# A change to a kernel

A Trainium2 kernel in raw Bass. Each change is traced through the code before it is run; then its result is given, and at the end why.

## The inputs

From the reference program:

~~~python
kernel_name = 'mk_adj_preln_d1_adj_r2_481446'
_drawn_inputs = setup_inputs
def setup_inputs(seed: int=0):
    np.random.seed(seed)
    _w = jnp.asarray
    def _rec_inputs():
        import jax
        import jax.numpy as jnp
        _gk = jax.random.key(seed)
        x = 7.22e-05 + 1 * jax.random.normal(jax.random.fold_in(_gk, 1), (64, 128, 1024), jnp.float32)
        _a = jax.random.bernoulli(jax.random.fold_in(_gk, 2), 0.125, (128, 128))
        _a = jnp.logical_or(_a, jnp.swapaxes(_a, -1, -2))
        _a = jnp.logical_or(_a, jnp.eye(128, dtype=bool))
        _af = _a.astype(jnp.float32)
        _af = _af * jax.random.uniform(jax.random.fold_in(_gk, 3), (128, 128), jnp.float32, 0.05, 0.27663)
        adj = _af
        return (x, adj)
    x, adj = _rec_inputs()
    def _L0_gnn_setup():
        import jax, jax.numpy as jnp
        import numpy as np
        N, B, T = (1024, 16, 128)
        key = jax.random.key(seed)
        k1, k2, k3, k4 = jax.random.split(key, 4)
        x = jax.random.normal(k1, (B, T, N), dtype=jnp.float32)
        weight = jax.random.normal(k2, (T, T), dtype=jnp.float32) * (1.0 / np.sqrt(T))
        bias = jax.random.normal(k3, (T,), dtype=jnp.float32) * 0.01
        u = jax.random.uniform(k4, (N * N, 2), dtype=jnp.float32, minval=1e-06, maxval=1.0 - 1e-06)
        gumbel = -jnp.log(-jnp.log(u))
        return {'x': x, 'weight': weight, 'bias': bias, 'gumbel': gumbel}
    _L0_gnn_all = _L0_gnn_setup()
    _L0_gnn_in = {k: v for k, v in _L0_gnn_all.items() if k in ('bias', 'gumbel')}
    del _L0_gnn_all
    return {'x': x, 'adj': adj, 'L0_gnn_bias': _L0_gnn_in['bias'], 'L0_gnn_gumbel': _L0_gnn_in['gumbel']}
def setup_inputs(seed=0):
    import zlib
    import numpy as np
    out = dict(_drawn_inputs(seed))
    spreads = {}
    factors = {'L0_gnn_bias': 8.0, 'L0_gnn_gumbel': 3.781}
    for name, (base, spread) in spreads.items():
        noise = np.random.default_rng([zlib.crc32(name.encode()), seed]).standard_normal(out[name].shape)
        drawn = base * np.exp(spread * noise) if base else spread * noise
        out[name] = jnp.asarray(drawn.astype(out[name].dtype))
    for name, factor in factors.items():
        out[name] = (out[name] * factor).astype(out[name].dtype)
    return out
~~~

## The kernel

This version passes the check below. Lines that stand in the diff are not repeated here, as marked.

~~~python
from contextlib import ExitStack
import concourse.bass as bass
from concourse import mybir
ALU = mybir.AluOpType
ACT = mybir.ActivationFunctionType
F32 = mybir.dt.float32
# ... lines 7 to 18 stand in the diff
    S = N // P
    H = N // 2
    G = 4
    RING = 4
    STEPS = B // G // RING
    CHUNKS_STEP = S // STEPS
    XB = 4
    assert T == P and B % (G * RING) == 0 and S % STEPS == 0 and CHUNKS_STEP == 2 and B % XB == 0
    x_btn = x.rearrange("b t n -> t b n")
    out_btn = out.rearrange("b t n -> t b n")
    gumbel_rows = gumbel.rearrange("(c p n) k -> p c n k", p=P, n=N)
    bias_col = bias.rearrange("(t a) -> t a", a=1)
    with ExitStack() as ctx:
        top = [16512]
        def place(offset, name, shape, dtype):
            return nc.alloc_sbuf_tensor_at(name, shape, dtype, offset=offset)
        def region(size):
            start = top[0]
            top[0] += size
            return start
        def keep(name, shape, dtype=F32):
            size = 1
            for s in shape[1:]:
                size *= s
            return place(region(-(-size * (2 if dtype in (BF16, F16) else 4) // 32) * 32), name, shape, dtype)
        def sem(name):
            return ctx.enter_context(nc.semaphore(name))
        ROW = 4 * N
# ... lines 47 to 69 stand in the diff
        col_a = keep("col_a", [P, S])
        col_b = keep("col_b", [P, S])
# ... lines 72 to 77 stand in the diff
        self_common = keep("self_common", [P, S])
        all_common = keep("all_common", [P, S])
        max_common = keep("max_common", [P, 1])
        inv_max = keep("inv_max", [P, 1])
        a = region(RING * G * ROW)
        x1 = place(a, "x1", [P, RING, G, N], F32)
        W_hi = place(a, "W_hi", [P, S, N], F32R)
        W_lo = place(a + S * ROW, "W_lo", [P, S, N], F32R)
        b_ = region(S * ROW)
        noise = place(b_, "noise", [P, S, N], F32)
        y = place(b_, "y", [P, N], F32)
# ... lines 89 to 109 stand in the diff
        ps = ctx.enter_context(nc.psum_tensor("ps", [P, 4, N], F32))
        SUM, COLS, ROWS, Y = 0, 1, 2, 3
        consts_ready = sem("consts_ready")
        consts_zero = sem("consts_zero")
# ... lines 114 to 131 stand in the diff
        sumsq_done = sem("sumsq_done")
        col_v_ready = sem("col_v_ready")
        col_sqrt_ready = sem("col_sqrt_ready")
        col_step = sem("col_step")
        diag_ready = sem("diag_ready")
        row_done = sem("row_done")
        feats_ready = sem("feats_ready")
# ... lines 139 to 154 stand in the diff
        x2_in = [sem(f"x2_in{k}") for k in range(XB)]
        h_ready = sem("h_ready")
        h_hi_ready = sem("h_hi_ready")
        h_lo_ready = sem("h_lo_ready")
        y_done = sem("y_done")
        y_ready = sem("y_ready")
        y_hi_ready = sem("y_hi_ready")
        y_lo_ready = sem("y_lo_ready")
        agg_done = sem("agg_done")
        scaled_ready = sem("scaled_ready")
        result_ready = sem("result_ready")
        result_stored = [sem(f"result_stored{k}") for k in range(2)]
        def rows(t):
            return t.rearrange("p (c n) -> p c n", n=P)
# ... lines 169 to 192 stand in the diff
                sp.wait_ge(result_ready, b + 1)
                sp.dma_start(out_btn[:, ds(b, 1), :], result[:, parity:parity + 1]).then_inc(result_stored[parity], 16)
            with sp.Fori(0, B // XB - 1) as i:
                b = i * XB
                for k in range(XB):
                    store(b + k, k % 2)
                    sp.dma_start(x2[:, k:k + 1], x_btn[:, ds(b + k + XB, 1), :]).then_inc(x2_in[k], 16)
            for k in range(XB):
                store(B - XB + k, k % 2)
            for k in range(2):
                sp.wait_ge(result_stored[k], 16 * (B // 2 + 1))
        @block.gpsimd
        def _(pool):
            pool.memset(ident[:], 0.0).then_inc(consts_zero, 1)
            pool.memset(ones[:], 1.0).then_inc(consts_ready, 1)
            pool.memset(zeros[:], 0.0).then_inc(consts_ready, 1)
            pool.wait_ge(consts_zero, 1)
            pool.affine_select(out=ident[:], in_=ident[:], compare_op=ALU.not_equal, fill=1.0, base=0,
# ... lines 211 to 242 stand in the diff
            with pool.Fori(0, B // XB - 1) as i:
                b = i * XB + 3
                for k in range(XB):
                    low_h(b + k + 1)
                    low_y(b + k, (3 + k) % 2)
# ... lines 248 to 287 stand in the diff
                act.copy(h_hi[:], h[:]).then_inc(h_hi_ready, 1)
            def high_y(b, parity):
                act.wait_ge(y_ready, b + 1)
# ... lines 291 to 304 stand in the diff
                    high_h(b, k, i)
                    high_y(b - 1, (k + 1) % 2)
            high_y(B - 1, (B - 1) % 2)
        @block.vector
        def _(dve):
            def refine(v, root, inv, tmp, out_, sem_, n0):
                dve.reciprocal(inv, root).then_inc(sem_, 1)
                dve.wait_ge(sem_, n0 + 1)
                dve.tensor_tensor(tmp[0], inv, inv, ALU.mult).then_inc(sem_, 1)
                dve.wait_ge(sem_, n0 + 2)
                dve.tensor_tensor(tmp[1], tmp[0], v, ALU.mult).then_inc(sem_, 1)
                dve.wait_ge(sem_, n0 + 3)
                dve.tensor_scalar(tmp[2], tmp[1], -0.5, 1.5, ALU.mult, ALU.add).then_inc(sem_, 1)
# ... lines 318 to 348 stand in the diff
            dve.wait_ge(avg_ready, 1)
            dve.tensor_tensor(feats[:], avg[:], ps[:, ROWS], ALU.mult).then_inc(feats_ready, 1)
            dve.wait_ge(noise_made, S)
            for s in range(S):
# ... lines 353 to 389 stand in the diff
                if not (isinstance(b, int) and b == 0):
                    dve.wait_ge(y_hi_ready, b)
                    dve.wait_ge(y_lo_ready, b)
# ... lines 393 to 399 stand in the diff
                                         in1=x2[:, slot], op0=ALU.add, op1=ALU.add).then_inc(result_ready, 1)
# ... lines 401 to 409 stand in the diff
                    b = i * XB + k
                    scale_y(b)
                    finish(b - 1, (k + 1) % 2, (k - 1) % XB, 16 * (i * 2 + (k - 1) // 2 + 1))
# ... lines 413 to 431 stand in the diff
                mm = pe.matmul(ps[:, COLS, s:s + 1], avg_sq[:, s * P:s * P + P], ones[:, 0:1], start=True, stop=True)
            mm.then_inc(sumsq_done, 1)
            def spread_diag(n):
                pe.wait_ge(diag_ready, n)
                for half in range(2):
                    mm = pe.matmul(ps[:, ROWS, half * H:half * H + H], ones[:],
                                   diag[:, half * (S // 2):(half + 1) * (S // 2), :], start=True, stop=True)
                mm.then_inc(row_done, 1)
            spread_diag(1)
            pe.wait_ge(feats_ready, 1)
            for s in range(S):
                if s >= 2:
                    pe.wait_ge(adj_ready, s - 1)
                for half in range(2):
                    mm = pe.matmul(ps[:, s % 2, half * H:half * H + H], feats[:, s * P:s * P + P],
                                   feats[:, half * H:half * H + H], start=True, stop=True)
                mm.then_inc(sim_done, 1)
# ... lines 449 to 472 stand in the diff
                                       nmask[:, c, half * H:half * H + H], start=(c == 0), stop=(c == S - 1))
                mm.then_inc(common_done, 1)
            def project(b):
                pe.wait_ge(h_hi_ready, b + 1)
                pe.wait_ge(h_lo_ready, b + 1)
                if not (isinstance(b, int) and b == 0):
                    pe.wait_ge(y_ready, b)
                for s in range(S):
                    node = slice(s * P, s * P + P)
                    pe.matmul(ps[:, Y, node], h_hi[:, node], w_hi[:], start=True, stop=False)
# ... lines 483 to 517 stand in the diff
                    project(b + k + 1)
                    aggregate(b + k, (1 + k) % 2)
            aggregate(B - 1, (B - 1) % 2)
_INS = ['x', 'adj', 'L0_gnn_bias', 'L0_gnn_gumbel']
_OUTS = [((64, 128, 1024), 'float32')]
def kernel(**inputs):
    import numpy as _np
    import concourse.bacc as _bacc
    from concourse import mybir as _mybir
    from concourse.bass_utils import run_bass_kernel_spmd as _run
    nc = _bacc.Bacc("TRN2", target_bir_lowering=False, num_devices=1)
    arrays, args = {}, []
    for name in _INS:
        a = _np.ascontiguousarray(inputs[name])
        arrays[f"in_{name}_dram"] = a
        args.append(nc.dram_tensor(f"in_{name}_dram", a.shape, _mybir.dt.from_np(a.dtype), kind="ExternalInput").ap())
    for i, (shape, dtype) in enumerate(_OUTS):
        dt = _mybir.dt.from_np(_np.dtype(dtype))
        args.append(nc.dram_tensor(f"out_{i}_dram", shape, dt, kind="ExternalOutput").ap())
    gnn_program(nc, *args)
    r = _run(nc, [arrays], core_ids=[0])
    got = tuple(r.results[0][f"out_{i}_dram"] for i in range(len(_OUTS)))
    return got[0]
~~~

## The check

Each version is built for the chip and then run in the instruction-level simulator with its race detector on. The run must end, and the outputs must be finite and agree with the reference within bounds. A version can fail by a data race, a semaphore race, a deadlock, NaN or inf, wrong values, a read of memory that it has not written, or a refusal by the build. The simulator fills memory that was never written with NaN and refuses most reads of bytes that still belong to an earlier tile.

## Change 1, to the kernel above

~~~diff
--- before.py
+++ after.py
@@ -7,12 +7,17 @@
 F32R = mybir.dt.float32r
 BF16 = mybir.dt.bfloat16
 F16 = mybir.dt.float16
+I32 = mybir.dt.int32
 AX_X = mybir.AxisListType.X
 RMAX = bass.bass_isa.ReduceOp.max
 ds = bass.ds
 EPS = 1e-5
 NORM_MIN = 1e-12
 DEG_MIN = 1e-6
+H_SCALE = 1024.0
+W_TOP = 2.0 ** 14
+W_MIN = 1e-30
+EXPONENT = 0x7F800000
 def gnn_program(nc, x, weight, bias, gumbel, out):
     B, T, N = x.shape
     P = 128
@@ -47,23 +52,30 @@
         ident = keep("ident", [P, P])
         ident_bf = keep("ident_bf", [P, P], BF16)
         ones = keep("ones", [P, P])
-        ones_r = keep("ones_r", [P, 2], F32R)
         zeros = keep("zeros", [P, H])
         w_in = keep("w_in", [P, P])
-        w_hi = keep("w_hi", [P, P], F32R)
-        w_lo = keep("w_lo", [P, P], F32R)
+        w_cols = keep("w_cols", [P, P])
+        w_hi = keep("w_hi", [P, P], F16)
+        w_lo = keep("w_lo", [P, P], F16)
+        w_max = keep("w_max", [P, 1])
+        w_pow = keep("w_pow", [P, 1])
+        w_pow_inv = keep("w_pow_inv", [P, 1])
+        unscale = keep("unscale", [P, 1])
         bias_sb = keep("bias_sb", [P, 1])
-        halves = keep("halves", [P, G, 2, 6])
-        mean_var = keep("mean_var", [P, G, 2])
+        halves = keep("halves", [P, 2, G, 2, 6])
+        mean_var = keep("mean_var", [P, 2, G, 2])
+        waiting = keep("waiting", [P, 1])
+        c_eps, c_neg, c_half, c_three = (keep(f"c_{n}", [P, G]) for n in ("eps", "neg", "half", "three"))
         var_eps = keep("var_eps", [P, G])
-        waiting = keep("waiting", [P, 1])
+        var_half = keep("var_half", [P, G])
+        neg_mean = keep("neg_mean", [P, G])
         stdev = keep("stdev", [P, G])
         inv0 = keep("inv0", [P, G])
         newton_a = keep("newton_a", [P, G])
         newton_b = keep("newton_b", [P, G])
         newton_c = keep("newton_c", [P, G])
-        rstd = keep("rstd", [P, B])
-        shift = keep("shift", [P, B])
+        affine = keep("affine", [P, 2, 2, G])
+        norms = keep("norms", [P, B // G, 2, G])
         col_v = keep("col_v", [P, S])
         col_sqrt = keep("col_sqrt", [P, S])
         col_inv = keep("col_inv", [P, S])
@@ -72,6 +84,7 @@
         col_c = keep("col_c", [P, S])
         inv_norm = keep("inv_norm", [P, S])
         degree = keep("degree", [P, S])
+        degree_n = keep("degree_n", [P, S])
         has_edge = keep("has_edge", [P, S])
         dinv = keep("dinv", [P, S])
         dinv_out = keep("dinv_out", [P, S])
@@ -89,21 +102,25 @@
         y_hi = place(b_ + ROW, "y_hi", [P, 2, N], F32R)
         y_lo = place(b_ + 3 * ROW, "y_lo", [P, 2, N], F32R)
         scaled = place(b_ + 5 * ROW, "scaled", [P, 2, N], F32)
+        adj_t = place(b_ + 4 * ROW, "adj_t", [P, S, N], BF16)
         c_ = region(4 * ROW)
         pairs = place(c_, "pairs", [P, 2, N, 2], F32)
         square = place(c_, "square", [P, 2, N], F32)
-        edges_common = place(c_ + 2 * ROW, "edges_common", [P, 2, N], F16)
+        weights = place(c_ + 2 * ROW, "weights", [P, 2, N], F32)
         adj = place(region(S * N * 2), "adj", [P, S, N], BF16)
         nmask = place(region(S * N * 2), "nmask", [P, S, N], BF16)
         x2 = place(region(XB * ROW), "x2", [P, XB, N], F32)
-        h = place(region(ROW), "h", [P, N], F32)
-        h_hi = place(region(ROW), "h_hi", [P, N], F32R)
-        h_lo = place(region(ROW), "h_lo", [P, N], F32R)
+        hs = region(ROW)
+        share = place(hs, "share", [P, N], F32)
+        h = place(hs, "h", [P, N], F32)
+        h_hi = place(region(ROW // 2), "h_hi", [P, N], F16)
+        h_lo = place(region(ROW // 2), "h_lo", [P, N], F16)
         g_ = region(4 * ROW)
         avg = place(g_, "avg", [P, N], F32)
         avg_sq = place(g_ + ROW, "avg_sq", [P, N], F32)
         feats = place(g_ + 2 * ROW, "feats", [P, N], F32)
         result = place(g_, "result", [P, 2, N], F32)
+        products = place(g_ + 2 * ROW, "products", [P, N], F32)
         dinv_row = place(g_ + 2 * ROW, "dinv_row", [P, N], F32)
         diag = place(g_ + 3 * ROW, "diag", [P, S, P], F32)
         assert top[0] <= nc.sbuf_usable_end
@@ -114,18 +131,24 @@
         params_in = sem("params_in")
         w_hi_ready = sem("w_hi_ready")
         w_lo_ready = sem("w_lo_ready")
-        ones_r_ready = sem("ones_r_ready")
-        x1_in = [sem(f"x1_in{k}") for k in range(RING)]
+        w_turned = sem("w_turned")
+        w_pow_step = sem("w_pow_step")
+        w_cols_ready = sem("w_cols_ready")
+        share_zero = sem("share_zero")
+        x1_in = [[sem(f"x1_in{k}_{pair}") for pair in range(2)] for k in range(RING)]
         pairs_in = [sem(f"pairs_in{k}") for k in range(2)]
         noise_made = sem("noise_made")
         halves_ready = sem("halves_ready")
         mean_var_ready = sem("mean_var_ready")
         var_eps_ready = sem("var_eps_ready")
         stdev_ready = sem("stdev_ready")
+        inv0_ready = sem("inv0_ready")
         newton_step = sem("newton_step")
-        norm_ready = sem("norm_ready")
+        affine_ready = sem("affine_ready")
+        norms_ready = sem("norms_ready")
         h1_ready = sem("h1_ready")
-        h1_summed = sem("h1_summed")
+        pair_summed = sem("pair_summed")
+        share_summed = sem("share_summed")
         sum_done = sem("sum_done")
         avg_ready = sem("avg_ready")
         avg_sq_ready = sem("avg_sq_ready")
@@ -139,16 +162,17 @@
         sim_done = sem("sim_done")
         adj_ready = sem("adj_ready")
         sym_done = sem("sym_done")
-        nmask_act = sem("nmask_act")
-        nmask_dve = sem("nmask_dve")
+        adj_t_ready = sem("adj_t_ready")
+        nmask_offdiag = sem("nmask_offdiag")
+        nmask_ready = sem("nmask_ready")
         common_done = sem("common_done")
         self_ready = sem("self_ready")
-        edges_all = sem("edges_all")
-        edges_ready = sem("edges_ready")
+        square_all = sem("square_all")
         square_ready = sem("square_ready")
+        degree_ready = sem("degree_ready")
+        weights_ready = sem("weights_ready")
         W_hi_ready = sem("W_hi_ready")
         W_lo_ready = sem("W_lo_ready")
-        deg_done = sem("deg_done")
         max_ready = sem("max_ready")
         dinv_ready = sem("dinv_ready")
         dinv_row_ready = sem("dinv_row_ready")
@@ -169,24 +193,27 @@
         block = ctx.enter_context(nc.Block())
         @block.sync
         def _(sp):
-            def load_group(j, k):
-                sp.dma_start(x1[:, k], x_btn[:, ds((j * RING + k) * G, G), :]).then_inc(x1_in[k], 16)
-            def load_pairs(j, k):
-                sp.dma_start(pairs[:, k], gumbel_rows[:, j * 2 + k]).then_inc(pairs_in[k], 16)
+            def load_pair(start, k, pair):
+                sp.dma_start(x1[:, k, 2 * pair:2 * pair + 2], x_btn[:, ds(start, 2), :]).then_inc(x1_in[k][pair], 16)
             for k in range(RING):
-                load_group(0, k)
+                for pair in range(2):
+                    load_pair(k * G + 2 * pair, k, pair)
                 if k == 0:
                     sp.dma_start(w_in[:], weight).then_inc(params_in, 16)
                     sp.dma_start(bias_sb[:], bias_col).then_inc(params_in, 16)
-                if k % 2:
-                    load_pairs(0, k // 2)
             with sp.Fori(1, STEPS) as j:
                 for k in range(RING):
-                    sp.wait_ge(h1_summed, (j - 1) * RING + k + 1)
-                    load_group(j, k)
-                    if k % 2:
-                        sp.wait_ge(noise_made, (j - 1) * 2 + k // 2 + 1)
-                        load_pairs(j, k // 2)
+                    g = (j - 1) * RING + k
+                    for pair in range(2):
+                        start = sp.snap((j * RING + k) * G + 2 * pair)
+                        sp.wait_ge(pair_summed, 2 * g + pair + 1)
+                        if pair == 0:
+                            sp.wait_ge(share_summed, g + 1)
+                        load_pair(start, k, pair)
+            for c in range(S):
+                if c >= 2:
+                    sp.wait_ge(noise_made, c - 1)
+                sp.dma_start(pairs[:, c % 2], gumbel_rows[:, c]).then_inc(pairs_in[c % 2], 16)
             for k in range(XB):
                 sp.dma_start(x2[:, k], x_btn[:, k]).then_inc(x2_in[k], 16)
             def store(b, parity):
@@ -211,32 +238,56 @@
                                pattern=[[-1, P]], channel_multiplier=1).then_inc(consts_ready, 1)
             pool.wait_ge(consts_ready, 3)
             pool.tensor_copy(ident_bf[:], ident[:]).then_inc(consts_ready, 1)
-            pool.wait_ge(params_in, 32)
-            pool.wait_ge(w_hi_ready, 1)
-            pool.tensor_tensor(w_lo[:], w_in[:], w_hi[:].bitcast(F32), ALU.subtract).then_inc(w_lo_ready, 1)
+            for tile, value in ((c_eps, EPS), (c_neg, -1.0), (c_half, H_SCALE / 2), (c_three, 1.5 * H_SCALE)):
+                pool.memset(tile[:], value).then_inc(consts_ready, 1)
+            pool.memset(share[:], 0.0).then_inc(share_zero, 1)
+            pool.wait_ge(consts_ready, 8)
+            pool.wait_ge(share_zero, 1)
             with pool.Fori(0, STEPS) as j:
-                for k in range(2):
-                    pool.wait_ge(pairs_in[k], 16 * (j + 1))
-                    pool.tensor_tensor(noise[:, ds(j * 2 + k, 1), :], pairs[:, k:k + 1, :, 1], pairs[:, k:k + 1, :, 0],
-                                       ALU.subtract).then_inc(noise_made, 1)
+                for k in range(RING):
+                    g = j * RING + k
+                    mean, var = (mean_var[:, k % 2, :, n] for n in range(2))
+                    scale, shift = (affine[:, k % 2, n] for n in range(2))
+                    pool.wait_ge(mean_var_ready, (g + 1) * G)
+                    pool.tensor_tensor(var_eps[:], var, c_eps[:], ALU.add).then_inc(var_eps_ready, 1)
+                    pool.tensor_tensor(neg_mean[:], mean, c_neg[:], ALU.mult).then_inc(newton_step, 1)
+                    pool.wait_ge(var_eps_ready, g + 1)
+                    pool.tensor_tensor(var_half[:], var_eps[:], c_half[:], ALU.mult).then_inc(newton_step, 1)
+                    pool.wait_ge(inv0_ready, g + 1)
+                    pool.tensor_tensor(newton_a[:], inv0[:], inv0[:], ALU.mult).then_inc(newton_step, 1)
+                    pool.wait_ge(newton_step, 6 * g + 3)
+                    pool.tensor_tensor(newton_b[:], newton_a[:], var_half[:], ALU.mult).then_inc(newton_step, 1)
+                    pool.wait_ge(newton_step, 6 * g + 4)
+                    pool.tensor_tensor(newton_c[:], c_three[:], newton_b[:], ALU.subtract).then_inc(newton_step, 1)
+                    pool.wait_ge(newton_step, 6 * g + 5)
+                    pool.tensor_tensor(scale, newton_c[:], inv0[:], ALU.mult).then_inc(newton_step, 1)
+                    pool.wait_ge(newton_step, 6 * g + 6)
+                    pool.tensor_tensor(shift, neg_mean[:], scale, ALU.mult).then_inc(affine_ready, 1)
+                    pool.wait_ge(h1_ready, g * G + 1)
+                    pool.tensor_tensor(share[:], share[:], x1[:, k, 0], ALU.add).then_inc(share_summed, 1)
+            for c in range(S):
+                pool.wait_ge(pairs_in[c % 2], 16 * (c // 2 + 1))
+                pool.tensor_tensor(noise[:, c], pairs[:, c % 2, :, 1], pairs[:, c % 2, :, 0],
+                                   ALU.subtract).then_inc(noise_made, 1)
             def low_h(b):
                 pool.wait_ge(h_hi_ready, b + 1)
                 if not (isinstance(b, int) and b == 0):
                     pool.wait_ge(y_done, b)
-                pool.tensor_tensor(h_lo[:], h[:], h_hi[:].bitcast(F32), ALU.subtract).then_inc(h_lo_ready, 1)
+                pool.tensor_tensor(h_lo[:], h[:], h_hi[:], ALU.subtract).then_inc(h_lo_ready, 1)
             def low_y(b, parity):
                 pool.wait_ge(y_hi_ready, b + 1)
                 if not (isinstance(b, int) and b < 2):
                     pool.wait_ge(agg_done, b - 1)
                 pool.tensor_tensor(y_lo[:, parity], y[:], y_hi[:, parity].bitcast(F32),
                                    ALU.subtract).then_inc(y_lo_ready, 1)
-            for s in range(S):
+            low_h(0)
+            for s in range(S):
+                if s == S - 1:
+                    pool.wait_ge(self_ready, S)
+                    pool.partition_all_reduce(all_common[:], self_common[:], P, RMAX).then_inc(max_ready, 1)
                 pool.wait_ge(W_hi_ready, s + 1)
-                pool.tensor_tensor(W_lo[:, s], square[:, s % 2], W_hi[:, s].bitcast(F32),
+                pool.tensor_tensor(W_lo[:, s], weights[:, s % 2], W_hi[:, s].bitcast(F32),
                                    ALU.subtract).then_inc(W_lo_ready, 1)
-            pool.wait_ge(self_ready, S)
-            pool.partition_all_reduce(all_common[:], self_common[:], P, RMAX).then_inc(max_ready, 1)
-            low_h(0)
             for b in range(3):
                 low_h(b + 1)
                 low_y(b, b % 2)
@@ -248,40 +299,38 @@
             low_y(B - 1, (B - 1) % 2)
         @block.scalar
         def _(act):
-            act.wait_ge(params_in, 32)
-            act.copy(w_hi[:], w_in[:]).then_inc(w_hi_ready, 1)
-            act.wait_ge(consts_ready, 1)
-            act.copy(ones_r[:], ones[:, 0:2]).then_inc(ones_r_ready, 1)
-            with act.Fori(0, STEPS) as j:
+            act.wait_ge(w_turned, 2)
+            act.copy(w_hi[:], ps[:, Y, 0:P]).then_inc(w_hi_ready, 1)
+            def stdev_of(g):
+                act.wait_ge(var_eps_ready, g + 1)
+                act.activation(stdev[:], var_eps[:], ACT.Sqrt).then_inc(stdev_ready, 1)
+            def h1(g, k, q):
+                act.activation(x1[:, k, q], x1[:, k, q], ACT.Relu, scale=affine[:, k % 2, 0, q:q + 1],
+                               bias=affine[:, k % 2, 1, q:q + 1]).then_inc(h1_ready, 1)
+            def h1_group(j, k, last=False):
+                g = j * RING + k
+                act.wait_ge(affine_ready, g + 1)
+                for q in range(G):
+                    if q == G - 1 and not last:
+                        stdev_of(g + 1)
+                    h1(g, k, q)
+            stdev_of(0)
+            with act.Fori(0, STEPS - 1) as j:
                 for k in range(RING):
-                    g = j * RING + k
-                    act.wait_ge(var_eps_ready, g + 1)
-                    act.activation(stdev[:], var_eps[:], ACT.Sqrt).then_inc(stdev_ready, 1)
-                    act.wait_ge(norm_ready, g + 1)
-                    for q in range(G):
-                        act.activation(x1[:, k, q], x1[:, k, q], ACT.Relu, scale=rstd[:, ds(g * G + q, 1)],
-                                       bias=shift[:, ds(g * G + q, 1)]).then_inc(h1_ready, 1)
+                    h1_group(j, k)
+            for k in range(RING):
+                h1_group(STEPS - 1, k, last=(k == RING - 1))
             act.wait_ge(sum_done, 1)
-            act.activation(avg_sq[:], ps[:, SUM], ACT.Square, scale=1.0 / B).then_inc(avg_sq_ready, 1)
-            act.activation(avg[:], ps[:, SUM], ACT.Copy, scale=1.0 / B).then_inc(avg_ready, 1)
+            act.activation(avg_sq[:], ps[:, SUM], ACT.Square, scale=1.0 / (B * H_SCALE)).then_inc(avg_sq_ready, 1)
+            act.activation(avg[:], ps[:, SUM], ACT.Copy, scale=1.0 / (B * H_SCALE)).then_inc(avg_ready, 1)
             act.wait_ge(col_v_ready, 1)
             act.activation(col_sqrt[:], col_v[:], ACT.Sqrt).then_inc(col_sqrt_ready, 1)
-            for s in range(S):
-                act.wait_ge(sym_done, s + 1)
-                act.activation(nmask[:, s, 0:H], ps[:, 2 + s % 2, 0:H], ACT.Sign).then_inc(nmask_act, 1)
-            for s in range(S):
-                act.wait_ge(edges_ready, s + 1)
-                if s >= 2:
-                    act.wait_ge(W_lo_ready, s - 1)
-                act.activation(square[:, s % 2], edges_common[:, s % 2], ACT.Square).then_inc(square_ready, 1)
-                act.wait_ge(square_ready, s + 1)
-                act.copy(W_hi[:, s], square[:, s % 2]).then_inc(W_hi_ready, 1)
             def high_h(b, slot, turn):
                 act.wait_ge(x2_in[slot], 16 * (turn + 1))
                 if not (isinstance(b, int) and b == 0):
                     act.wait_ge(h_lo_ready, b)
-                act.activation(h[:], x2[:, slot], ACT.Relu, scale=rstd[:, ds(b, 1)],
-                               bias=shift[:, ds(b, 1)]).then_inc(h_ready, 1)
+                scale, shift = (norms[:, ds(turn, 1), n, slot:slot + 1] for n in range(2))
+                act.activation(h[:], x2[:, slot], ACT.Relu, scale=scale, bias=shift).then_inc(h_ready, 1)
                 act.wait_ge(h_ready, b + 1)
                 if not (isinstance(b, int) and b == 0):
                     act.wait_ge(y_done, b)
@@ -291,14 +340,32 @@
                 if not (isinstance(b, int) and b < 2):
                     act.wait_ge(agg_done, b - 1)
                 act.copy(y_hi[:, parity], y[:]).then_inc(y_hi_ready, 1)
+            act.wait_ge(norms_ready, B // G)
             high_h(0, 0, 0)
+            for s in range(S):
+                act.wait_ge(sym_done, s + 1)
+                act.copy(adj_t[:, s], ps[:, 2 + s % 2]).then_inc(adj_t_ready, 1)
+            for s in range(S):
+                act.wait_ge(common_done, s + 1)
+                if s >= 2:
+                    act.wait_ge(weights_ready, s - 1)
+                    act.wait_ge(degree_ready, s - 1)
+                act.activation(square[:, s % 2], ps[:, s % 2], ACT.Square).then_inc(square_all, 1)
+                if s:
+                    act.wait_ge(weights_ready, s)
+                    act.copy(W_hi[:, s - 1], weights[:, (s - 1) % 2]).then_inc(W_hi_ready, 1)
             act.wait_ge(col_v_ready, 2)
             act.activation(col_sqrt[:], col_v[:], ACT.Sqrt).then_inc(col_sqrt_ready, 1)
-            act.wait_ge(row_done, 2)
-            act.copy(dinv_row[:], ps[:, ROWS]).then_inc(dinv_row_ready, 1)
-            for b in range(3):
-                high_h(b + 1, b + 1, 0)
-                high_y(b, b % 2)
+            act.wait_ge(weights_ready, S)
+            act.copy(W_hi[:, S - 1], weights[:, (S - 1) % 2]).then_inc(W_hi_ready, 1)
+            high_y(0, 0)
+            for b in range(1, 4):
+                high_h(b, b, 0)
+                if b > 1:
+                    high_y(b - 1, (b - 1) % 2)
+                if b == 1:
+                    act.wait_ge(row_done, 2)
+                    act.copy(dinv_row[:], ps[:, ROWS]).then_inc(dinv_row_ready, 1)
             with act.Fori(1, B // XB) as i:
                 for k in range(XB):
                     b = i * XB + k
@@ -318,31 +385,59 @@
                 dve.wait_ge(sem_, n0 + 4)
                 dve.tensor_tensor(out_, tmp[2], inv, ALU.mult).then_inc(sem_, 1)
                 dve.wait_ge(sem_, n0 + 5)
-            with dve.Fori(0, STEPS) as j:
+            dve.wait_ge(w_turned, 1)
+            dve.tensor_reduce(w_max[:], ps[:, Y, 0:P], AX_X, ALU.max, apply_absolute_value=True).then_inc(w_pow_step, 1)
+            dve.wait_ge(w_pow_step, 1)
+            dve.tensor_scalar(w_pow[:], w_max[:], W_MIN, None, ALU.max).then_inc(w_pow_step, 1)
+            dve.wait_ge(w_pow_step, 2)
+            dve.tensor_scalar(w_pow_inv[:].bitcast(I32), w_pow[:].bitcast(I32), EXPONENT, None,
+                              ALU.bitwise_and).then_inc(w_pow_step, 1)
+            dve.wait_ge(w_pow_step, 3)
+            dve.tensor_scalar(unscale[:], w_pow_inv[:], 1.0 / (W_TOP * H_SCALE), None, ALU.mult).then_inc(w_pow_step, 1)
+            dve.reciprocal(w_pow[:], w_pow_inv[:]).then_inc(w_pow_step, 1)
+            dve.wait_ge(w_pow_step, 5)
+            dve.tensor_scalar(w_cols[:], ps[:, Y, 0:P], w_pow[:, 0:1], W_TOP, ALU.mult, ALU.mult).then_inc(w_cols_ready, 1)
+            dve.wait_ge(w_hi_ready, 1)
+            dve.tensor_tensor(w_lo[:], ps[:, Y, 0:P], w_hi[:], ALU.subtract).then_inc(w_lo_ready, 1)
+            def invert(g):
+                dve.wait_ge(stdev_ready, g + 1)
+                dve.reciprocal(inv0[:], stdev[:]).then_inc(inv0_ready, 1)
+            def note(g, parity):
+                dve.wait_ge(affine_ready, g + 1)
+                dve.tensor_scalar(norms[:, ds(g, 1)], affine[:, parity:parity + 1], 1.0, None,
+                                  ALU.mult).then_inc(norms_ready, 1)
+            def statistics(j, k, first=False):
+                g = j * RING + k
+                for q in range(G):
+                    if q % 2 == 0:
+                        dve.wait_ge(x1_in[k][q // 2], 16 * (j + 1))
+                    dve.bn_stats(halves[:, k % 2, q, 0], x1[:, k, q, 0:H]).then_inc(halves_ready, 1)
+                    if q:
+                        dve.wait_ge(halves_ready, (g * G + q) * 2)
+                    dve.bn_stats(halves[:, k % 2, q, 1], x1[:, k, q, H:N]).then_inc(halves_ready, 1)
+                    if q:
+                        dve.bn_aggr(mean_var[:, k % 2, q - 1], halves[:, k % 2, q - 1]).then_inc(mean_var_ready, 1)
+                    if q == 0 and not first:
+                        invert(g - 1)
+                    if q == G - 1 and not first:
+                        note(g - 1, (k - 1) % 2)
+                dve.wait_ge(halves_ready, (g + 1) * G * 2)
+                dve.memset(waiting[:], 0.0)
+                dve.bn_aggr(mean_var[:, k % 2, G - 1], halves[:, k % 2, G - 1]).then_inc(mean_var_ready, 1)
+            for k in range(RING):
+                statistics(0, k, first=(k == 0))
+            with dve.Fori(1, STEPS) as j:
                 for k in range(RING):
-                    g = j * RING + k
-                    dve.wait_ge(x1_in[k], 16 * (j + 1))
-                    for q in range(G):
-                        for half in range(2):
-                            dve.bn_stats(halves[:, q, half], x1[:, k, q, half * H:half * H + H]).then_inc(halves_ready, 1)
-                    dve.wait_ge(halves_ready, (g + 1) * 2 * G)
-                    dve.memset(waiting[:], 0.0)
-                    for q in range(G):
-                        dve.bn_aggr(mean_var[:, q], halves[:, q]).then_inc(mean_var_ready, 1)
-                    dve.wait_ge(mean_var_ready, (g + 1) * G)
-                    dve.tensor_scalar(var_eps[:], mean_var[:, :, 1], EPS, None, ALU.add).then_inc(var_eps_ready, 1)
-                    dve.wait_ge(stdev_ready, g + 1)
-                    refine(var_eps[:], stdev[:], inv0[:], (newton_a[:], newton_b[:], newton_c[:]),
-                           rstd[:, ds(g * G, G)], newton_step, g * 5)
-                    dve.scalar_tensor_tensor(out=shift[:, ds(g * G, G)], in0=mean_var[:, :, 0], scalar=-1.0,
-                                             in1=rstd[:, ds(g * G, G)], op0=ALU.mult, op1=ALU.mult).then_inc(norm_ready, 1)
+                    statistics(j, k)
+            invert(B // G - 1)
+            note(B // G - 1, 1)
             dve.wait_ge(sumsq_done, 1)
             dve.tensor_scalar(col_v[:], ps[:, COLS, 0:S], NORM_MIN ** 2, None, ALU.max).then_inc(col_v_ready, 1)
             dve.wait_ge(col_sqrt_ready, 1)
             cols = (col_a[:], col_b[:], col_c[:])
             refine(col_v[:], col_sqrt[:], col_inv[:], cols, inv_norm[:], col_step, 0)
             ident_rows = ident[:].unsqueeze(1).to_broadcast([P, S, P])
-            dve.wait_ge(consts_ready, 4)
+            dve.wait_ge(consts_ready, 8)
             dve.tensor_tensor(diag[:], ident_rows, inv_norm[:].unsqueeze(2).to_broadcast([P, S, P]),
                               ALU.mult).then_inc(diag_ready, 1)
             dve.wait_ge(row_done, 1)
@@ -353,37 +448,39 @@
                 dve.wait_ge(sim_done, s + 1)
                 dve.tensor_tensor(adj[:, s], ps[:, s % 2], noise[:, s], ALU.is_gt).then_inc(adj_ready, 1)
             for s in range(S):
-                dve.wait_ge(sym_done, s + 1)
-                dve.tensor_scalar(nmask[:, s, H:N], ps[:, 2 + s % 2, H:N], 1.0, None, ALU.min).then_inc(nmask_dve, 1)
+                node = slice(s * P, s * P + P)
+                dve.wait_ge(adj_t_ready, s + 1)
+                dve.tensor_tensor(nmask[:, s], adj[:, s], adj_t[:, s], ALU.max).then_inc(nmask_offdiag, 1)
+                dve.wait_ge(nmask_offdiag, s + 1)
+                dve.tensor_tensor(nmask[:, s, node], nmask[:, s, node], ident_bf[:], ALU.max).then_inc(nmask_ready, 1)
             for s in range(S):
                 node = slice(s * P, s * P + P)
                 dve.wait_ge(common_done, s + 1)
+                dve.tensor_reduce(self_common[:, s:s + 1], ps[:, s % 2, node], AX_X, ALU.max).then_inc(self_ready, 1)
+                dve.wait_ge(square_all, s + 1)
+                dve.scalar_tensor_tensor(out=square[:, s % 2, node], in0=ps[:, s % 2, node], scalar=1.0,
+                                         in1=square[:, s % 2, node], op0=ALU.is_gt,
+                                         op1=ALU.mult).then_inc(square_ready, 1)
+                dve.wait_ge(square_ready, s + 1)
+                dve.tensor_tensor_reduce(products[:], square[:, s % 2], adj_t[:, s], 1.0, 0.0, ALU.mult, ALU.add,
+                                         degree[:, s:s + 1]).then_inc(degree_ready, 1)
                 if s >= 2:
-                    dve.wait_ge(square_ready, s - 1)
-                dve.tensor_tensor(edges_common[:, s % 2], ps[:, s % 2], adj[:, s], ALU.mult).then_inc(edges_all, 1)
-                dve.tensor_reduce(self_common[:, s:s + 1], ps[:, s % 2, node], AX_X, ALU.max).then_inc(self_ready, 1)
-                dve.wait_ge(edges_all, s + 1)
-                dve.scalar_tensor_tensor(out=edges_common[:, s % 2, node], in0=ps[:, s % 2, node], scalar=1.0,
-                                         in1=edges_common[:, s % 2, node], op0=ALU.is_gt,
-                                         op1=ALU.mult).then_inc(edges_ready, 1)
+                    dve.wait_ge(W_lo_ready, s - 1)
+                dve.tensor_tensor(weights[:, s % 2], square[:, s % 2], adj[:, s], ALU.mult).then_inc(weights_ready, 1)
             dve.wait_ge(max_ready, 1)
             dve.tensor_reduce(max_common[:], all_common[:], AX_X, ALU.max).then_inc(col_step, 1)
             dve.wait_ge(col_step, 6)
             dve.reciprocal(inv_max[:], max_common[:]).then_inc(col_step, 1)
             dve.wait_ge(col_step, 7)
-            dve.wait_ge(deg_done, 1)
-            dve.tensor_scalar(degree[:], ps[:, COLS, 0:2 * S:2], inv_max[:, 0:1], None, ALU.mult).then_inc(col_step, 1)
+            dve.wait_ge(degree_ready, S)
+            dve.tensor_scalar(degree_n[:], degree[:], inv_max[:, 0:1], None, ALU.mult).then_inc(col_step, 1)
             dve.wait_ge(col_step, 8)
-            dve.tensor_scalar(col_v[:], degree[:], DEG_MIN, None, ALU.max).then_inc(col_v_ready, 1)
-            dve.tensor_scalar(has_edge[:], degree[:], 0.0, None, ALU.is_gt).then_inc(col_step, 1)
+            dve.tensor_scalar(col_v[:], degree_n[:], DEG_MIN, None, ALU.max).then_inc(col_v_ready, 1)
+            dve.tensor_scalar(has_edge[:], degree_n[:], 0.0, None, ALU.is_gt).then_inc(col_step, 1)
             dve.wait_ge(col_sqrt_ready, 2)
             refine(col_v[:], col_sqrt[:], col_inv[:], cols, inv_norm[:], col_step, 9)
             dve.tensor_tensor(dinv[:], inv_norm[:], has_edge[:], ALU.mult).then_inc(dinv_ready, 1)
             dve.wait_ge(dinv_ready, 1)
-            dve.tensor_scalar(dinv_out[:], dinv[:], inv_max[:, 0:1], None, ALU.mult).then_inc(dinv_ready, 1)
-            dve.wait_ge(dinv_ready, 2)
-            dve.tensor_tensor(diag[:], ident_rows, dinv_out[:].unsqueeze(2).to_broadcast([P, S, P]),
-                              ALU.mult).then_inc(diag_ready, 1)
             dinv_rows = dinv[:].unsqueeze(2).to_broadcast([P, S, P])
             def scale_y(b):
                 dve.wait_ge(y_done, b + 1)
@@ -393,7 +490,8 @@
                 dve.tensor_tensor(rows(y[:]), rows(ps[:, Y]), dinv_rows, ALU.mult).then_inc(y_ready, 1)
             def finish(b, parity, slot, stored):
                 dve.wait_ge(agg_done, b + 1)
-                dve.tensor_tensor(scaled[:, parity], ps[:, parity], dinv_row[:], ALU.mult).then_inc(scaled_ready, 1)
+                dve.scalar_tensor_tensor(out=scaled[:, parity], in0=ps[:, parity], scalar=unscale[:, 0:1],
+                                         in1=dinv_row[:], op0=ALU.mult, op1=ALU.mult).then_inc(scaled_ready, 1)
                 dve.wait_ge(scaled_ready, b + 1)
                 dve.wait_ge(result_stored[parity], stored)
                 dve.scalar_tensor_tensor(out=result[:, parity], in0=scaled[:, parity], scalar=bias_sb[:, 0:1],
@@ -401,9 +499,15 @@
             dve.nop().then_inc(result_stored[0], 16)
             dve.nop().then_inc(result_stored[1], 16)
             scale_y(0)
+            dve.tensor_scalar(dinv_out[:], dinv[:], inv_max[:, 0:1], None, ALU.mult).then_inc(dinv_ready, 1)
+            dve.wait_ge(dinv_ready, 2)
+            dve.tensor_tensor(diag[:], ident_rows, dinv_out[:].unsqueeze(2).to_broadcast([P, S, P]),
+                              ALU.mult).then_inc(diag_ready, 1)
+            scale_y(1)
             dve.wait_ge(dinv_row_ready, 1)
             for b in range(3):
-                scale_y(b + 1)
+                if b:
+                    scale_y(b + 1)
                 finish(b, b % 2, b, 16 * (b // 2 + 1))
             with dve.Fori(1, B // XB) as i:
                 for k in range(XB):
@@ -413,19 +517,29 @@
             finish(B - 1, (B - 1) % 2, XB - 1, 16 * ((B - 1) // 2 + 1))
         @block.tensor
         def _(pe):
+            def turn(src):
+                pe.transpose(ps[:, Y, 0:P], src, ident[:]).then_inc(w_turned, 1)
             pe.wait_ge(consts_ready, 4)
             for half in range(2):
                 pe.matmul(ps[:, SUM, half * H:half * H + H], ident[:], zeros[:], start=True, stop=False)
+            pe.wait_ge(params_in, 32)
+            turn(w_in[:])
+            pe.wait_ge(w_cols_ready, 1)
+            turn(w_cols[:])
             with pe.Fori(0, STEPS) as j:
                 for k in range(RING):
-                    for q in range(G):
-                        pe.wait_ge(h1_ready, (j * RING + k) * G + q + 1)
+                    g = j * RING + k
+                    for q in range(1, G):
+                        pe.wait_ge(h1_ready, g * G + q + 1)
                         for half in range(2):
                             mm = pe.matmul(ps[:, SUM, half * H:half * H + H], ident[:],
                                            x1[:, k, q, half * H:half * H + H], start=False, stop=False)
-                    mm.then_inc(h1_summed, 1)
+                        if q % 2:
+                            mm.then_inc(pair_summed, 1)
+            pe.wait_ge(share_summed, B // G)
             for half in range(2):
-                mm = pe.matmul(ps[:, SUM, half * H:half * H + H], ident[:], zeros[:], start=False, stop=True)
+                mm = pe.matmul(ps[:, SUM, half * H:half * H + H], ident[:], share[:, half * H:half * H + H],
+                               start=False, stop=True)
             mm.then_inc(sum_done, 1)
             pe.wait_ge(avg_sq_ready, 1)
             for s in range(S):
@@ -449,24 +563,15 @@
             pe.wait_ge(adj_ready, S)
             for s in range(S):
                 if s >= 2:
-                    pe.wait_ge(nmask_act, s - 1)
-                    pe.wait_ge(nmask_dve, s - 1)
-                for half in range(2):
-                    bank = ps[:, 2 + s % 2, half * H:half * H + H]
-                    mine = range(half * (S // 2), (half + 1) * (S // 2))
-                    for d in mine:
-                        block_d = bank[:, (d - mine[0]) * P:(d - mine[0] + 1) * P]
-                        pe.matmul(block_d, adj[:, d, s * P:s * P + P], ident_bf[:], start=(d == mine[0]), stop=False)
-                        if d == s:
-                            pe.matmul(block_d, ident_bf[:], ident_bf[:], start=False, stop=False)
-                    mm = pe.matmul(bank, ident_bf[:], adj[:, s, half * H:half * H + H], start=False, stop=True)
+                    pe.wait_ge(adj_t_ready, s - 1)
+                for d in range(S):
+                    mm = pe.matmul(ps[:, 2 + s % 2, d * P:d * P + P], adj[:, d, s * P:s * P + P], ident_bf[:],
+                                   start=True, stop=True)
                 mm.then_inc(sym_done, 1)
-            pe.wait_ge(nmask_act, S)
-            pe.wait_ge(nmask_dve, S)
+            pe.wait_ge(nmask_ready, S)
             for s in range(S):
                 if s >= 2:
-                    pe.wait_ge(edges_ready, s - 1)
-                    pe.wait_ge(self_ready, s - 1)
+                    pe.wait_ge(square_ready, s - 1)
                 for c in range(S):
                     for half in range(2):
                         mm = pe.matmul(ps[:, s % 2, half * H:half * H + H], nmask[:, c, s * P:s * P + P],
@@ -483,35 +588,30 @@
                     pe.matmul(ps[:, Y, node], h_hi[:, node], w_lo[:], start=False, stop=False)
                     mm = pe.matmul(ps[:, Y, node], h_lo[:, node], w_hi[:], start=False, stop=True)
                 mm.then_inc(y_done, 1)
-            def aggregate(b, parity):
+            def aggregate(b, parity, first=False):
                 pe.wait_ge(y_hi_ready, b + 1)
-                pe.wait_ge(y_lo_ready, b + 1)
                 if not (isinstance(b, int) and b < 2):
                     pe.wait_ge(scaled_ready, b - 1)
                 for s in range(S):
-                    node = slice(s * P, s * P + P)
-                    for y_part, W_part in ((y_hi, W_hi), (y_hi, W_lo), (y_lo, W_hi)):
+                    if first:
+                        pe.wait_ge(W_lo_ready, s + 1)
+                    for W_part in (W_hi, W_lo):
                         for half in range(2):
-                            mm = pe.matmul(ps[:, parity, half * H:half * H + H], y_part[:, parity, node],
-                                           W_part[:, s, half * H:half * H + H],
-                                           start=(s == 0 and y_part is y_hi and W_part is W_hi),
-                                           stop=(s == S - 1 and y_part is y_lo))
+                            pe.matmul(ps[:, parity, half * H:half * H + H], y_hi[:, parity, s * P:s * P + P],
+                                      W_part[:, s, half * H:half * H + H],
+                                      start=(s == 0 and W_part is W_hi), stop=False)
+                pe.wait_ge(y_lo_ready, b + 1)
+                for s in range(S):
+                    for half in range(2):
+                        mm = pe.matmul(ps[:, parity, half * H:half * H + H], y_lo[:, parity, s * P:s * P + P],
+                                       W_hi[:, s, half * H:half * H + H], start=False, stop=(s == S - 1))
                 mm.then_inc(agg_done, 1)
             pe.wait_ge(w_lo_ready, 1)
             project(0)
-            pe.wait_ge(W_hi_ready, S)
-            pe.wait_ge(W_lo_ready, S)
-            pe.wait_ge(ones_r_ready, 1)
-            for s in range(S):
-                for c in range(S):
-                    for part in (W_hi, W_lo):
-                        mm = pe.matmul(ps[:, COLS, 2 * s:2 * s + 2], part[:, c, s * P:s * P + P], ones_r[:],
-                                       start=(c == 0 and part is W_hi), stop=(c == S - 1 and part is W_lo))
-            mm.then_inc(deg_done, 1)
+            project(1)
+            pe.wait_ge(square_ready, S)
+            aggregate(0, 0, first=True)
             spread_diag(2)
-            project(1)
-            pe.wait_ge(edges_ready, S)
-            aggregate(0, 0)
             with pe.Fori(0, (B - 2) // 2) as i:
                 b = i * 2 + 1
                 for k in range(2):
~~~

### Trace

1. Hunks in order.
- Constants: I32, H_SCALE, W_TOP, W_MIN, EXPONENT.
- Tiles: `w_hi`/`w_lo` become F16. `w_cols`, `w_pow*`, `unscale`, `affine`, `norms` are new; `halves` and `mean_var` get two slots; `ones_r` goes.
- Aliases: `adj_t` over the noise region, `weights` in `c_`, `share` over `h`, `products` over `feats`/`dinv_row`.
- Semaphores: many renamed; `x1_in` is per pair.
- Sync: pair loads, then all `pairs` loads after x1.
- Pool: the Newton step, `share`, and the order of `low_h(0)`, W_lo and the reduce.
- Scalar: `stdev_of` ahead of the last h1, `adj_t` copies, Square from PSUM.
- Vector: weight scaling, pipelined statistics, masks, degree.
- Tensor: weight transposes, three h1 planes per group, `adj_t` transposes, split `aggregate`.

2. Weight path. The second positional input is `adj`, so `weight` is that matrix; its diagonal is at least 0.05, so no column maximum is zero. `turn(w_in[:])` fills `ps[:, Y, 0:P]` with output columns on partitions. The steps number 1 to 5 through the reciprocal; unscale and reciprocal both follow wait 3. `w_cols` waits for 5. The second transpose waits `w_cols_ready`, so the reduce and scaling reads of Y are over. `w_hi` waits `w_turned` 2 and `w_lo` waits `w_hi_ready`, so Scalar and Vector do not read Y together. Values stay below 2 * 2^14 = 32768, within fp16; h is about 6 * 1024 at most. Is the mask legal? The Trainium skill (DVE scalar operands) says that a bit-vector immediate is a raw 32-bit pattern, and both views are 4-byte. `unscale` carries 2^e / (2^14 * 1024), exactly the inverse of both scales, on the output partition that `finish` uses.

3. Statistics. For g=0, q=1 Vector issues the first half, waits `halves_ready` 2, issues the second and aggregates q=0. At q=3 it aggregates 2; the end waits 8 and aggregates 3, so `mean_var_ready` is 4. For g=1 at q=0, `invert(0)` waits stdev 1. Pool's g=0 makes var_eps 1 first, and Scalar's `stdev_of(0)` precedes its loop. Newton counts are three at `6*g+3`, then 4, 5, 6. The result is (1.5*H - inv0²*var*H/2)*inv0 = 1024*rstd, and shift = -mean*scale. Group 15 ends with `invert(15)` and `note(15, 1)`, so norms reaches 16.

4. Can slots be overwritten early? `mean_var` slot 0 is rewritten in group 2 at q=1, after `invert(1)`, which needs var_eps(1), queued on Pool behind every read of group 0. `affine` slot 0 is rewritten for group 2 after inv0(2), whose stdev was issued by Scalar after all of h1(0); `note(0)` precedes mean_var(2). `neg_mean` is rewritten after Pool waited `h1_ready, g * G + 1`, which needs `affine_ready`. `share` adds to itself with no direct wait on `share_summed`, but `newton_step` waits on later Pool operations stand between two adds, and each Q7 core keeps to its own 16 partitions in sequence. That order is enough for the bytes.

5. Ring. For j=1, k=0 pair 0 reloads at `pair_summed` 1 and `share_summed` 1: plane 1 was multiplied and plane 0 was added by Pool. Pair 1 waits 2, which PE gives after q=3. At the last trip, j=3, k=3, g=11: 23, 24 and share 12 match. Scalar's `stdev_of(g+1)` needs group g+1 loaded, which waits only on group g-3, so no cycle forms. The final group omits it with `last`. SUM ends with `share` after `share_summed` 16; the scale 1/(64*1024) undoes H_SCALE.

6. Aliases. `h` is first written after Scalar's `sum_done` wait, so PE has read `share`. `pairs` is finished when Vector passes `noise_made` 8; square and weights come later. `adj_t` takes rows 4 to 7 of the noise region after `sym_done`, which needs all adj and so all noise reads. `y_lo` slot 1 and `scaled` overlap `adj_t`, but follow `scale_y(1)`, past the last degree read. W_hi over x1 follows `sum_done`. `products` is last written before `diag_ready` 2, and `dinv_row` follows `row_done` 2.

7. Masks. `adj[:, d, s*P:...]` against identity gives row block s of the transpose; every product has start and stop, so clearing bank bits loses nothing. Slots 2 and 3 wait `adj_t_ready`. Vector maxes adj, adj_t and the diagonal: the earlier mask. `nmask_ready` 8 gates the products.

8. Common loop. Square(s) waits weights and degree s-1, protecting slot s%2; weights(s) waits `W_lo_ready` s-1. Run: s=0 square, degree, weights 1. At s=1 Scalar squares, then copies W_hi 0. At s=2 weights needs W_lo 1, available. Pool's reduce at s=7 needs only self 8, and W_hi 7 is made after col_sqrt, which needs that reduce: acyclic. PE rewrites ps[s%2] at `square_ready` s-1, and Vector's masking waited `square_all`, so both readers are finished. Degree as a row sum of square times adj_t equals the old column sum, since common is symmetric.

9. PSUM banks in that loop. After `common_done` s+1, `tensor_reduce(self_common...)` on Vector and `act.activation(square..., ps[:, s % 2], ACT.Square)` on Scalar both start, and only the later masking waits `square_all`. For s=0 the reduce reads bank 0 while Square reads banks 0 and 1. The Trainium skill (PSUM) says that two engines reading one bank and quadrant at once collide on silicon. The check is a simulator run, however. Neither access writes, so the bytes are the same under either order; whether its detector counts two reads as a bank conflict is not shown. This stays an open risk.

10. Tail. `scale_y(0)` needs project(0), whose h_lo came before the W loop. Scalar runs `high_y(0)`, then `high_h(1)`; Pool runs `low_h(1)`, then `low_y(0)`; project(1) needs `y_ready` 1; aggregate(0) follows, then `spread_diag(2)`, whose diag was made before `scale_y(1)`. `row_done` 2 releases dinv_row, then finish(0). For b=1, scale_y(2) meets project(2). Scalar's high_y calls 0, 1, 2 and the loop's first high_y(3) leave no gap. The last trip is unchanged.

11. New operands: Pool touches SBUF only; `norms[:, ds(turn, 1), n, slot:slot + 1]` is one value per partition, with turn as the group because G = XB = 4. `w_hi` F16 against `h_hi` F16 is a uniform pair. Space shrinks: h parts save 4 KiB, small tiles add hundreds of bytes.

12. Counts, slots, aliases and algebra all close. The riskiest new access is Scalar's Square of `ps[:, s % 2]`: its later PE overwrite is closed by `pe.wait_ge(square_ready, s - 1)`, while the simultaneous Vector read in step 9 is the one opening, ranked as a possible bank conflict. The forecast is a pass, with that as the main alternative.

Verdict before the run: it passes the check (chance of passing: 66 in 100).

### Result

The version failed with a data race.

~~~text
PsumBankConflict: PSUM bank conflict (core 0): Activation READ(ps) and the earlier DVE READ(ps) both use PSUM bank 0, partitions 0-31, and nothing orders them: the earlier instruction is DVE instruction #280 and engine Activation is only synchronized with DVE instructions through #279.
Prior Instruction I-1281 : DVE TensorReduce wait:S[common_done]>=1 out=[dt.float32@self_common_91_set:[[8, 128], [1, 1]]] in=[dt.float32@ps_set:[[4096, 128], [1, 128]]] op=AluOpType.max axis=AxisListType.X  update:S[self_ready]++1
Current Instruction I-717 : ACT Activation wait:S[common_done]>=1 out=[dt.float32@square_105_set:[[2048, 128], [1, 1024]]] in=[dt.float32@ps_set:[[4096, 128], [1, 1024]], 0, 1, 0] func=ActivationFunctionType.Square  update:S[square_all]++1
~~~

## Trying a fix

Step 9 of the trace found this pair. DVE instruction #280 is the `tensor_reduce` into `self_common`; Scalar's Square also waits only for `common_done` 1, so it is ordered through #279 alone. Both read bank 0. Placing the reduce behind the printed `square_all` wait orders every `s`.

~~~diff
--- before.py
+++ after.py
@@ -457,6 +457,6 @@
                 node = slice(s * P, s * P + P)
                 dve.wait_ge(common_done, s + 1)
+                dve.wait_ge(square_all, s + 1)
                 dve.tensor_reduce(self_common[:, s:s + 1], ps[:, s % 2, node], AX_X, ALU.max).then_inc(self_ready, 1)
-                dve.wait_ge(square_all, s + 1)
                 dve.scalar_tensor_tensor(out=square[:, s % 2, node], in0=ps[:, s % 2, node], scalar=1.0,
                                          in1=square[:, s % 2, node], op0=ALU.is_gt,
~~~

Every Vector read of `ps[:, s % 2]` now follows Square(s), and the reduce still precedes the operation that signals `square_ready`, so PE's overwrite stays guarded. No count changes. Square(7) needs only weights and degree through s=6, so Pool's wait for `self_ready` 8 closes no cycle. Square(s+1) uses the other slot's banks. The main risk is a second fault in the tail, hidden because the run stopped at s=0; its waits and aliases appear closed. Chance of passing: 80 in 100.

The patched version passed the check.

The pass confirms that ordering the reduce after Square closes the conflict; this version was not run on a chip. The patch cures the fault, giving up the overlap of those two reads. A Scalar wait on `self_ready` before Square is another place. The forecast says "Square(7) needs only weights and degree through s=6"; the waits are for count 6, hence through s=5, and for `common_done` 8.

## Why change 1 failed

The deciding rule is that accesses by two engines to one PSUM bank and partition quadrant conflict when nothing orders them, even when both only read. The run enforces it, and the Trainium skill (PSUM) states it. Before the change, Vector alone read these banks in this loop, and Scalar squared `edges_common` in SBUF.

On a chip. A run on a chip could go wrong: with overlapping streams, the skill page measured ScalarE read against VectorE read raising `PSUM_COLLISION` on every execute, with colliding reads mostly wrong. This kernel on a chip is not run; there the overlap depends on timing.

The trace in hindsight. Step 9 found the exact pair and bank, then discounted it: "Neither access writes, so the bytes are the same under either order". That holds if one read follows the other, but no wait made either order happen, and the skill page the step had just cited says that colliding readers mostly get wrong data. Step 9 also left open whether the detector counts two reads as a conflict; the message shows that it does, and the result counts it as a data race. With no order between the instructions in the printed waits, the conflict should have decided the forecast. Step 12 instead ranked it as merely possible.

A comparison with the earlier loop would have pointed the same way: the reduce line stood in that passing kernel too, and only Scalar's move to reading PSUM was new.

Step 8 is sound as far as it goes: its `square_all` wait ordered the masking read after Square, but not the reduce that stood before it. The trace named no second fault, and the patched version showed none under the check.

To carry over. When a change moves an operation onto a second engine that reads PSUM directly, check every pair of that engine's reads with another engine's accesses, reads and writes alike, to the same bank and quadrant for an order between them. Two reads by two engines of one PSUM bank and quadrant, released by one semaphore value with no other order between them, are a conflict, not a harmless overlap.
